# A change to a kernel

A Trainium2 kernel in Tile for eight cores. Each change is traced through the code before it is run; then its result is given, and at the end why.

## The reference

~~~python
import numpy as np
import jax
import jax.numpy as jnp
def _softmax(x, axis=-1):
    return jax.nn.softmax(x, axis=axis)
def _gelu(x):
    return jax.nn.gelu(x, approximate=True)
def _silu(x):
    return jax.nn.silu(x)
def _sigmoid(x):
    return jax.nn.sigmoid(x)
def _layernorm(x, axis=-1, eps=1e-05):
    m = jnp.mean(x, axis=axis, keepdims=True)
    v = jnp.var(x, axis=axis, keepdims=True)
    return (x - m) / jnp.sqrt(v + eps)
def _scatter_add(tgt, idx, src, axis=0):
    return tgt.at[idx].add(src)
def _segment_sum(src, seg, n):
    return jax.ops.segment_sum(src, seg, n)
kernel_name = 'mk_macaron_d1_jaxref_r4_2dcbd9'
def setup_float32(seed: int=0):
    np.random.seed(seed)
    _w = jnp.asarray
    def _L0_attn_setup():
        import jax, jax.numpy as jnp
        import numpy as np
        B, S, E, H, KVH = (2, 256, 512, 16, 4)
        D = E // H
        RATIO = H // KVH
        NEG = -1e+30
        EPS = 1e-08
        LAM_INIT = 0.8 - 0.6 * float(np.exp(-0.3 * 0))
        def _rope(t):
            d2 = t.shape[-1]
            theta = 1.0 / 10000.0 ** (jnp.arange(0, d2, 2, dtype=jnp.float32) / d2)
            ang = jnp.arange(t.shape[1], dtype=jnp.float32)[:, None] * theta[None, :]
            cos = jnp.cos(ang)[None, :, None, :]
            sin = jnp.sin(ang)[None, :, None, :]
            tr = t.reshape(*t.shape[:-1], d2 // 2, 2)
            re, im = (tr[..., 0], tr[..., 1])
            out = jnp.stack([re * cos - im * sin, re * sin + im * cos], axis=-1)
            return out.reshape(t.shape)
        key = jax.random.key(0)
        ks = jax.random.split(key, 10)
        sc = 0.02
        return {'x': jax.random.normal(ks[0], (B, S, E), jnp.float32), 'Wq': jax.random.normal(ks[1], (E, 2 * H * D), jnp.float32) * sc, 'Wk': jax.random.normal(ks[2], (E, 2 * KVH * D), jnp.float32) * sc, 'Wv': jax.random.normal(ks[3], (E, KVH * D), jnp.float32) * sc, 'Wo': jax.random.normal(ks[4], (E, E), jnp.float32) * sc, 'lq1': jax.random.normal(ks[5], (H, D), jnp.float32) * 0.1, 'lq2': jax.random.normal(ks[6], (H, D), jnp.float32) * 0.1, 'lk1': jax.random.normal(ks[7], (H, D), jnp.float32) * 0.1, 'lk2': jax.random.normal(ks[8], (H, D), jnp.float32) * 0.1, 'rms_w': jnp.ones((D,), jnp.float32)}
    _L0_attn_in = _L0_attn_setup()
    def _L0_ffn_setup():
        import jax, jax.numpy as jnp
        import numpy as np
        NUM_EXPERTS = 16
        C = 1.0
        key = jax.random.key(0)
        k1, k2, k3 = jax.random.split(key, 3)
        b, s, h = (4, 512, 512)
        return {'x': jax.random.normal(k1, (b, s, h), dtype=jnp.float32), 'router_w': jax.random.normal(k2, (h, NUM_EXPERTS), dtype=jnp.float32) * 0.02, 'router_b': jnp.zeros((NUM_EXPERTS,), dtype=jnp.float32), 'expert_w': jax.random.normal(k3, (h, h), dtype=jnp.float32) * 0.02, 'expert_b': jnp.zeros((h,), dtype=jnp.float32)}
    _L0_ffn_in = _L0_ffn_setup()
    _d = {'L0_attn_x': _L0_attn_in['x'], 'L0_attn_Wq': _L0_attn_in['Wq'], 'L0_attn_Wk': _L0_attn_in['Wk'], 'L0_attn_Wv': _L0_attn_in['Wv'], 'L0_attn_Wo': _L0_attn_in['Wo'], 'L0_attn_lq1': _L0_attn_in['lq1'], 'L0_attn_lq2': _L0_attn_in['lq2'], 'L0_attn_lk1': _L0_attn_in['lk1'], 'L0_attn_lk2': _L0_attn_in['lk2'], 'L0_attn_rms_w': _L0_attn_in['rms_w'], 'L0_ffn_router_w': _L0_ffn_in['router_w'], 'L0_ffn_router_b': _L0_ffn_in['router_b'], 'L0_ffn_expert_w': _L0_ffn_in['expert_w'], 'L0_ffn_expert_b': _L0_ffn_in['expert_b']}
    _x0 = _d['L0_attn_x']
    _d['L0_attn_x'] = jax.random.normal(jax.random.fold_in(jax.random.key(0), 1), (8, 512, 512), dtype=_x0.dtype)
    del _x0
    return _d
def reference_float32(L0_attn_x, L0_attn_Wq, L0_attn_Wk, L0_attn_Wv, L0_attn_Wo, L0_attn_lq1, L0_attn_lq2, L0_attn_lk1, L0_attn_lk2, L0_attn_rms_w, L0_ffn_router_w, L0_ffn_router_b, L0_ffn_expert_w, L0_ffn_expert_b):
    def _L0_attn_ref(x, Wq, Wk, Wv, Wo, lq1, lq2, lk1, lk2, rms_w):
        import jax, jax.numpy as jnp
        import numpy as np
        B, S, E, H, KVH = (2, 256, 512, 16, 4)
        D = E // H
        RATIO = H // KVH
        NEG = -1e+30
        EPS = 1e-08
        LAM_INIT = 0.8 - 0.6 * float(np.exp(-0.3 * 0))
        def _rope(t):
            d2 = t.shape[-1]
            theta = 1.0 / 10000.0 ** (jnp.arange(0, d2, 2, dtype=jnp.float32) / d2)
            ang = jnp.arange(t.shape[1], dtype=jnp.float32)[:, None] * theta[None, :]
            cos = jnp.cos(ang)[None, :, None, :]
            sin = jnp.sin(ang)[None, :, None, :]
            tr = t.reshape(*t.shape[:-1], d2 // 2, 2)
            re, im = (tr[..., 0], tr[..., 1])
            out = jnp.stack([re * cos - im * sin, re * sin + im * cos], axis=-1)
            return out.reshape(t.shape)
        b, s, _ = x.shape
        q = (x @ Wq).reshape(b, s, H, 2 * D)
        k = (x @ Wk).reshape(b, s, KVH, 2 * D)
        v = (x @ Wv).reshape(b, s, KVH, D)
        q = _rope(q)
        k = _rope(k)
        k = jnp.repeat(k, RATIO, axis=2)
        v = jnp.repeat(v, RATIO, axis=2)
        qd = q.reshape(b, s, H, 2, D)
        kd = k.reshape(b, s, H, 2, D)
        energy = jnp.einsum('bqhad,bkhad->bahqk', qd, kd)
        causal = jnp.triu(jnp.ones((s, s), dtype=bool), 1)
        energy = jnp.where(causal, NEG, energy)
        scores = jax.nn.softmax(energy / np.sqrt(D), axis=-1)
        lam = (jnp.exp(jnp.sum(lq1 * lk1, -1)) - jnp.exp(jnp.sum(lq2 * lk2, -1)) + LAM_INIT)[None, :, None, None]
        diff = scores[:, 0] - lam * scores[:, 1]
        diff = jnp.where(causal, NEG, diff)
        diff = jax.nn.softmax(diff, axis=-1)
        att = jnp.einsum('bhqv,bvhd->bqhd', diff, v)
        att = att * jax.lax.rsqrt(jnp.mean(att * att, axis=-1, keepdims=True) + EPS) * rms_w
        att = att * (1.0 - LAM_INIT)
        return att.reshape(b, s, E) @ Wo
    def _L0_ffn_ref(x, router_w, router_b, expert_w, expert_b):
        import jax, jax.numpy as jnp
        import numpy as np
        NUM_EXPERTS = 16
        C = 1.0
        b, s, h = x.shape
        bs = b * s
        k = min(int(bs * C / NUM_EXPERTS), bs)
        xf = x.reshape(bs, h)
        logits = xf @ router_w + router_b
        S = jax.nn.softmax(logits, axis=-1)
        G, idx = jax.lax.top_k(S.T, k)
        tokens = xf[idx]
        out = jnp.einsum('ekh,hd->ekd', tokens, expert_w) + expert_b
        weighted = G[..., None] * out
        y = jnp.zeros((bs, h), dtype=x.dtype).at[idx.reshape(-1)].add(weighted.reshape(-1, h))
        return y.reshape(b, s, h)
    x = L0_attn_x
    x = x + 0.5 * _L0_ffn_ref(_layernorm(x, axis=-1), L0_ffn_router_w, L0_ffn_router_b, L0_ffn_expert_w, L0_ffn_expert_b)
    x = x + _L0_attn_ref(_layernorm(x, axis=-1), L0_attn_Wq, L0_attn_Wk, L0_attn_Wv, L0_attn_Wo, L0_attn_lq1, L0_attn_lq2, L0_attn_lk1, L0_attn_lk2, L0_attn_rms_w)
    x = x + 0.5 * _L0_ffn_ref(_layernorm(x, axis=-1), L0_ffn_router_w, L0_ffn_router_b, L0_ffn_expert_w, L0_ffn_expert_b)
    return x
_drawn_inputs = setup_float32
def setup_float32(seed=0):
    import zlib
    import numpy as np
    out = dict(_drawn_inputs(seed))
    spreads = {'L0_attn_rms_w': (1.0, 0.2), 'L0_ffn_router_b': (0.0, 0.8), 'L0_ffn_expert_b': (0.0, 0.1)}
    factors = {'L0_attn_Wq': 8.0,
     'L0_attn_Wk': 8.0,
     'L0_attn_lq1': 8.0,
     'L0_attn_lq2': 8.0,
     'L0_attn_lk1': 8.0,
     'L0_attn_lk2': 8.0}
    for name, (base, spread) in spreads.items():
        noise = np.random.default_rng([zlib.crc32(name.encode()), seed]).standard_normal(out[name].shape)
        drawn = base * np.exp(spread * noise) if base else spread * noise
        out[name] = jnp.asarray(drawn.astype(out[name].dtype))
    for name, factor in factors.items():
        out[name] = (out[name] * factor).astype(out[name].dtype)
    return out
def setup_inputs():
    return {k: jnp.asarray(v).astype(jnp.bfloat16) for k, v in setup_float32(0).items()}
def reference(**inputs):
    out = reference_float32(**{k: v.astype(jnp.float32) for k, v in inputs.items()})
    return jax.tree.map(lambda v: v.astype(jnp.bfloat16), out)
~~~

## The kernel

This version passes the check below. Parts that the changes do not touch are left out, as marked.

~~~python
import contextlib
import numpy as np
import ml_dtypes
import concourse.tile as tile
import concourse.bass as bass
from concourse import mybir
F32 = mybir.dt.float32
F16 = mybir.dt.float16
BF16 = mybir.dt.bfloat16
I32 = mybir.dt.int32
ALU = mybir.AluOpType
ACTF = mybir.ActivationFunctionType
AX = mybir.AxisListType
B, S, E, H, KVH, D = 8, 512, 512, 16, 4, 32
NE = 16
LAM_INIT = 0.8 - 0.6 * float(np.exp(-0.3 * 0))
NEG = -1e30
RG = [list(range(8))]
def input_shard_spec():
    return {"L0_attn_x": (("core_a", "core_b", "hbm"), None, None)}
def _consts():
    p = np.arange(128)
    ident = np.eye(128, dtype=np.float32)
    sel32 = (p[:, None] % 32 == p[None, :] % 32).astype(np.float32)
    m32 = np.where(np.arange(32)[None, :] > (p[:, None] % 32), NEG, 0.0).astype(np.float32)
    ones = np.ones((128, 128), np.float32)
    mk = np.zeros((128, 4, 128), np.float32)
# ... lines 28 to 33 left out
    for scale in (1.0,):
# ... lines 35 to 61 left out
    m32f = m32
# ... lines 63 to 68 left out
def kernel(tc, ins, outs):
# ... lines 70 to 79 left out
    with contextlib.ExitStack() as es:
        P1 = es.enter_context(tc.sbuf_pool(name="persist", bufs=1))
        W = es.enter_context(tc.sbuf_pool(name="work", bufs=2))
        WE = es.enter_context(tc.sbuf_pool(name="workee", bufs=3))
        W4 = es.enter_context(tc.sbuf_pool(name="work4", bufs=4))
        PE_ = es.enter_context(tc.psum_pool(name="pse", bufs=4))
        PD = es.enter_context(tc.psum_pool(name="psd", bufs=2))
        PM = es.enter_context(tc.psum_pool(name="psm", bufs=1))
        cb = P1.tile([128, cb_np.shape[1]], BF16, name="cb")
        nc.sync.dma_start(out=cb[:], in_=cb_d[:])
        x_sb = P1.tile([128, 4, 512], BF16, name="x_sb")
        for t in range(4):
            (nc.scalar if t % 2 else nc.sync).dma_start(out=x_sb[:, t, :], in_=x_in[0][128 * t:128 * t + 128, :])
        rw = P1.tile([128, 4, 16], BF16, name="rw")
        nc.scalar.dma_start(out=rw[:], in_=ins["L0_ffn_router_w"].rearrange("(c p) n -> p c n", p=128))
        rb = P1.tile([1, 16], BF16, name="rb")
        nc.scalar.dma_start(out=rb[:], in_=ins["L0_ffn_router_b"].rearrange("(o n) -> o n", o=1))
        cf = P1.tile([128, cf_np.shape[1]], F32, name="cf")
        nc.sync.dma_start(out=cf[:], in_=cf_d[:])
        be = P1.tile([1, 512], BF16, name="be")
        nc.scalar.dma_start(out=be[:], in_=ins["L0_ffn_expert_b"].rearrange("(o n) -> o n", o=1))
        We = P1.tile([128, 4, 512], BF16, name="We")
        nc.sync.dma_start(out=We[:], in_=ins["L0_ffn_expert_w"].rearrange("(c p) n -> p c n", p=128))
        ci = P1.tile([128, 8], I32, name="ci")
        nc.scalar.dma_start(out=ci[:], in_=ci_d[:])
        c16 = P1.tile([128, 16], F16, name="c16")
        nc.scalar.dma_start(out=c16[:], in_=c16_d[:])
        lq = P1.tile([16, 4, 32], BF16, name="lq")
        for i, nm in enumerate(["lq1", "lk1", "lq2", "lk2"]):
            nc.scalar.dma_start(out=lq[:, i, :], in_=ins["L0_attn_" + nm][:, :])
        Wk = P1.tile([128, 4, 256], BF16, name="Wk")
        nc.sync.dma_start(out=Wk[:], in_=ins["L0_attn_Wk"].rearrange("(c p) n -> p c n", p=128))
        Wq = P1.tile([128, 4, 1024], BF16, name="Wq")
        nc.sync.dma_start(out=Wq[:], in_=ins["L0_attn_Wq"].rearrange("(c p) n -> p c n", p=128))
        Wv = P1.tile([128, 4, 128], BF16, name="Wv")
        nc.sync.dma_start(out=Wv[:], in_=ins["L0_attn_Wv"].rearrange("(c p) n -> p c n", p=128))
        rope = P1.tile([128, 4, 512], F32, name="rope")
        nc.sync.dma_start(out=rope[:], in_=rope_d[:].rearrange("p (a n) -> p a n", a=4))
        Wo = P1.tile([128, 4, 512], BF16, name="Wo")
        rmsw = P1.tile([128, 1], BF16, name="rmsw")
# ... lines 120 to 123 left out
        ident = cb[:, 0:128]
        ones = cb[:, 128:256]
        sel32 = cb[:, 256:384]
        m32 = cb[:, 384:416]
        mk = cb[:, 416:928].rearrange("p (j k) -> p j k", j=4)
# ... lines 129 to 135 left out
        m32f = cf[:, 662:694]
        mhalf = cf[:, 694:758]
        state = {}
        def weight_prep():
            csr_ps = PM.tile([128, 16], F32, name="csr_ps", tag="mm")
            for c in range(4):
                nc.tensor.matmul(csr_ps[:], ones, rw[:, c, :], start=(c == 0), stop=(c == 3))
            rb_ps = PM.tile([128, 16], F32, name="rb_ps", tag="mm")
            nc.tensor.matmul(rb_ps[:], ones[0:1, :], rb[:], start=True, stop=True)
            csr = P1.tile([128, 16], F32, name="csr")
            nc.vector.tensor_scalar(out=csr[:], in0=csr_ps[:], scalar1=-1.0, scalar2=None, op0=ALU.mult)
            rbb = P1.tile([128, 16], F32, name="rbb")
            nc.vector.tensor_copy(rbb[:], rb_ps[:])
            state["csr"], state["rbb"] = csr, rbb
        def weight_prep2():
            ce_ps = PM.tile([128, 512], F32, name="ce_ps", tag="mm")
            for c in range(4):
                nc.tensor.matmul(ce_ps[:], ones, We[:, c, :], start=(c == 0), stop=(c == 3))
            Wec = P1.tile([128, 4, 512], BF16, name="Wec")
            for c in range(4):
                nc.vector.scalar_tensor_tensor(out=Wec[:, c, :], in0=ce_ps[:], scalar=-1.0 / 512, in1=We[:, c, :], op0=ALU.mult, op1=ALU.add)
            be_ps = PM.tile([128, 512], F32, name="be_ps", tag="mm")
            nc.tensor.matmul(be_ps[:], ones[0:1, :], be[:], start=True, stop=True)
            beh = P1.tile([128, 512], F32, name="beh")
            nc.scalar.mul(beh[:], be_ps[:], 0.5)
            state["Wec"], state["beh"] = Wec, beh
        def attn_prep():
            Wqp = P1.tile([128, 4, 2, 2, 4, 128], BF16, name="Wqp", tag="big")
            Wkp = P1.tile([128, 4, 2, 2, 128], BF16, name="Wkp")
# ... lines 165 to 176 left out
            ropek = P1.tile([128, 4, 512], F32, name="ropek")
            for i in range(4):
                nc.gpsimd.tensor_scalar(out=ropek[:, i, :], in0=rope[:, i, :], scalar1=float(1.0 / np.sqrt(D)), scalar2=None, op0=ALU.mult)
            rmsws = P1.tile([128, 1], F32, name="rmsws")
            nc.gpsimd.tensor_scalar(out=rmsws[:], in0=rmsw[:], scalar1=float(1.0 - LAM_INIT), scalar2=None, op0=ALU.mult)
            lp = W.tile([16, 2, 32], F32, name="lp")
            nc.gpsimd.tensor_mul(lp[:, 0, :], lq[:, 0, :], lq[:, 1, :])
            nc.gpsimd.tensor_mul(lp[:, 1, :], lq[:, 2, :], lq[:, 3, :])
            ls = W.tile([16, 2], F32, name="ls")
            nc.vector.tensor_reduce(out=ls[:], in_=lp[:], axis=AX.X, op=ALU.add)
            le = W.tile([16, 2], F32, name="le")
            nc.scalar.activation(le[:], ls[:], ACTF.Exp)
            lamh = W.tile([16, 1], F32, name="lamh")
            nc.vector.scalar_tensor_tensor(out=lamh[:], in0=le[:, 0:1], scalar=LAM_INIT, in1=le[:, 1:2], op0=ALU.add, op1=ALU.subtract)
            lamr = W.tile([16, 4], F32, name="lamr")
            nc.vector.tensor_scalar(out=lamr[:], in0=lamoh[0:16, :], scalar1=lamh[:], scalar2=None, op0=ALU.mult)
            lam_ps = PM.tile([128, 4], F32, name="lam_ps", tag="mm")
            nc.tensor.matmul(lam_ps[:], lamsel[0:16, :], lamr[:], start=True, stop=True)
            lam = P1.tile([128, 4], F32, name="lam")
            nc.vector.tensor_copy(lam[:], lam_ps[:])
            lamc = P1.tile([128, 4, 2], F32, name="lamc")
# ... lines 198 to 200 left out
            vt = P1.tile([128, 4, 4, 33], BF16, name="vt")
            nc.gpsimd.memset(vt[:], 1.0)
            kz = P1.tile([128, 4, 2, 512], BF16, name="kz")
# ... lines 204 to 206 left out
        def stats(tag):
            st = P1.tile([128, 4, 6], F32, name="st" + tag)
            mv = P1.tile([128, 4, 2], F32, name="mv" + tag)
            ve = P1.tile([128, 4], F32, name="ve" + tag)
            rstd = P1.tile([128, 4], F32, name="rstd" + tag)
            def f(t, src):
                nc.vector.bn_stats(st[:, t, :], src)
                nc.vector.bn_aggr(mv[:, t, :], st[:, t, :])
                nc.gpsimd.tensor_scalar(out=ve[:, t:t + 1], in0=mv[:, t, 1:2], scalar1=1e-5, scalar2=None, op0=ALU.add)
                nc.gpsimd.tensor_tensor(out=rstd[:, t:t + 1], in0=ve[:, t:t + 1], in1=mhalf[:, 0:1], op=ALU.pow)
            return f, mv, rstd
        def transpose_tile(sb, dst, t, eng):
            tp = PM.tile([128, 4, 128], BF16, name="tp", tag="mm")
            for c in range(4):
                nc.tensor.transpose(tp[:, c, :], sb[:, c * 128:(c + 1) * 128], ident)
            if eng is nc.scalar:
                eng.copy(dst[:, :, t * 128:(t + 1) * 128], tp[:])
            else:
                eng.tensor_copy(dst[:, :, t * 128:(t + 1) * 128], tp[:])
        class FFN:
            def __init__(self, tag):
                self.tag = tag
                self.sf, self.mv, self.rstd = stats(tag)
                self.hiT = P1.tile([128, 4, 512], BF16, name="hiT" + tag, tag="hiT")
                self.loT = P1.tile([128, 4, 512], BF16, name="loT" + tag, tag="We") if tag == "f2" else None
                self.Sx = P1.tile([128, 4, 16], F32, name="Sx" + tag)
                self.ST = P1.tile([16, 512], F32, name="ST" + tag, tag="ST")
                self.y = P1.tile([128, 4, 512], F32, name="y" + tag, tag="y")
                self.rh = P1.tile([128, 4], F32, name="rh" + tag)
            def pre(self, *args):
                for _ in self.pre_steps(*args):
                    pass
            def pre_steps(self, t, src, hi, lo, eng):
                transpose_tile(hi, self.hiT, t, eng)
                yield
                if lo is not None:
                    transpose_tile(lo, self.loT, t, eng)
                yield
                self.sf(t, src)
                yield
                lg = PM.tile([128, 16], F32, name="lg", tag="mm")
                Ts = [self.hiT] + ([self.loT] if lo is not None else [])
                for i, T in enumerate(Ts):
                    for c in range(4):
                        nc.tensor.matmul(lg[:], T[:, c, t * 128:(t + 1) * 128], rw[:, c, :], start=(i == 0 and c == 0), stop=(i == len(Ts) - 1 and c == 3))
                yield
                l1 = W.tile([128, 16], F32, name="l1")
                nc.vector.scalar_tensor_tensor(out=l1[:], in0=state["csr"][:], scalar=self.mv[:, t, 0:1], in1=lg[:], op0=ALU.mult, op1=ALU.add)
                l2 = W.tile([128, 16], F32, name="l2")
                nc.vector.scalar_tensor_tensor(out=l2[:], in0=l1[:], scalar=self.rstd[:, t:t + 1], in1=state["rbb"][:], op0=ALU.mult, op1=ALU.add)
                yield
                mx = W.tile([128, 1], F32, name="lmx")
                nc.vector.tensor_reduce(out=mx[:], in_=l2[:], axis=AX.X, op=ALU.max, negate=True)
                ex = W.tile([128, 16], F32, name="lexp")
                sm = W.tile([128, 1], F32, name="lsm")
                nc.scalar.activation(ex[:], l2[:], ACTF.Exp, bias=mx[:], scale=1.0, accum_out=sm[:])
                yield
                rs = W.tile([128, 1], F32, name="lrs")
                nc.vector.reciprocal(rs[:], sm[:])
                nc.vector.tensor_scalar(out=self.Sx[:, t, :], in0=ex[:], scalar1=rs[:], scalar2=None, op0=ALU.mult)
                yield
                stp = PM.tile([16, 128], F32, name="stp", tag="mm")
                nc.tensor.transpose(stp[:], self.Sx[:, t, :], identf)
                yield
                nc.vector.tensor_copy(self.ST[:, t * 128:(t + 1) * 128], stp[:])
            def expert(self, t):
                nc.gpsimd.tensor_scalar(out=self.rh[:, t:t + 1], in0=self.rstd[:, t:t + 1], scalar1=0.5, scalar2=None, op0=ALU.mult)
                u = PM.tile([128, 512], F32, name="u", tag="mm")
                for c in range(4):
                    nc.tensor.matmul(u[:], self.hiT[:, c, t * 128:(t + 1) * 128], state["Wec"][:, c, :], start=(c == 0), stop=(c == 3))
                nc.scalar.activation(self.y[:, t, :], u[:], ACTF.Copy, scale=self.rh[:, t:t + 1])
                nc.gpsimd.tensor_tensor(out=self.y[:, t, :], in0=self.y[:, t, :], in1=state["beh"][:], op=ALU.add)
            def exchange(self):
                self.recv = P1.tile([16, 512], F32, name="recv" + self.tag, tag="recv")
                with tc.collective(replica_groups=RG, shared_outs=[self.recv[:]], sems=1) as cc:
                    (sem,) = cc.sems
                    inc = cc.remote_dma_broadcast_einops(self.recv[:], self.ST[:], remote_sem=sem, rearrange="R (S e) t -> S (R e) t")
                    cc.wait_inc(sem, inc, acquire=[self.recv[:]])
            def select(self):
                tag, recv = self.tag, self.recv
                vps = [PE_.tile([128, 512], F32, name="vps%d" % i, tag="en")[:] for i in range(2)]
                for r2 in range(2):
                    nc.tensor.matmul(vps[r2], selr[0:16, r2 * 128:(r2 + 1) * 128], recv[:], start=True, stop=True)
                vals_t = P1.tile([128, 1024], F32, name="vals" + tag, tag="vals")
# ... lines 291 to 293 left out
                NR = 7
                lo_i = P1.tile([128, NR + 1], I32, name="lo_i" + tag)
                thr_i = P1.tile([128, NR], I32, name="thr_i" + tag)
                bs_i = P1.tile([128, NR], I32, name="bs_i" + tag)
                nc.vector.memset(lo_i[:, 0:1], 0)
                for r in range(NR):
                    s = 26 - 4 * r
                    th = ci[:, 0:1] if r == 0 else thr_i[:, r:r + 1]
                    junk = P1.tile([128, 1024], BF16, name="junk")
                    cnt = W.tile([128, 1], F16, name="cnt")
# ... lines 304 to 307 left out
                    tot = PM.tile([128, 16], F32, name="tot", tag="mm")
# ... lines 309 to 311 left out
                    j2 = W.tile([128, 16], F32, name="j2")
                    idx = W.tile([128, 1], F32, name="idx")
# ... lines 314 to 321 left out
                tsel = W.tile([128, 2], F32, name="tsel")
                nc.vector.tensor_scalar(out=tsel[:], in0=ohe, scalar1=lo_i[:, NR:NR + 1].bitcast(F32), scalar2=None, op0=ALU.mult)
                tps = PM.tile([128, 2], F32, name="tps", tag="mm")
                nc.tensor.matmul(tps[:], pick, tsel[:], start=True, stop=True)
                tmine = P1.tile([128, 2], F32, name="tmine" + tag)
                nc.vector.tensor_copy(tmine[:], tps[:])
                tall = P1.tile([128, 8, 2], F32, name="tall" + tag)
# ... lines 329 to 332 left out
                ge = W.tile([128, 4, 16], F32, name="ge")
# ... lines 334 to 336 left out
                self.w = P1.tile([128, 4], F32, name="w" + tag)
# ... lines 338 to 348 left out
        x1 = P1.tile([128, 4, 512], F32, name="x1")
        sfa, mva, rstda = stats("at")
        xT = P1.tile([128, 4, 512], BF16, name="xT", tag="hiT")
        for t in range(4):
            nc.vector.scalar_tensor_tensor(out=x1[:, t, :], in0=f1.y[:, t, :], scalar=f1.w[:, t:t + 1], in1=x_sb[:, t, :], op0=ALU.mult, op1=ALU.add)
            sfa(t, x1[:, t, :])
            xn = W.tile([128, 512], BF16, name="xn")
            nc.vector.tensor_scalar(out=xn[:], in0=x1[:, t, :], scalar1=mva[:, t, 0:1], scalar2=rstda[:, t:t + 1], op0=ALU.subtract, op1=ALU.mult)
            transpose_tile(xn, xT, t, nc.scalar)
        qT = P1.tile([128, 2, 16, 4, 32], BF16, name="qT")
        kT = P1.tile([128, 2, 512], BF16, name="kT", tag="recv")
        kz = state["kz"]
        vt, Wqp, Wkp, lam = state["vt"], state["Wqp"], state["Wkp"], state["lam"]
        def proj(lhs, a, tab, dst):
            ps, sw = [PE_.tile([128, 512], F32, name="pj%d" % i, tag="en")[:] for i in range(2)]
            for c in range(4):
                nc.tensor.matmul(ps, lhs(c, 0), xT[:, c, :], start=(c == 0), stop=(c == 3))
            for c in range(4):
                nc.tensor.matmul(sw, lhs(c, 1), xT[:, c, :], start=(c == 0), stop=(c == 3))
            t1 = W.tile([128, 512], F32, name="t1")
            t2 = W.tile([128, 512], F32, name="t2")
            nc.vector.tensor_tensor(out=t1[:], in0=ps, in1=tab[:, 2 * a, :], op=ALU.mult)
            nc.vector.tensor_tensor(out=t2[:], in0=sw, in1=tab[:, 2 * a + 1, :], op=ALU.mult)
            nc.gpsimd.tensor_tensor(out=dst, in0=t1[:].rearrange("p (j q) -> p j q", q=32), in1=t2[:].rearrange("p (j q) -> p j q", q=32), op=ALU.add)
# ... lines 373 to 379 left out
        for t in range(4):
            ps = PM.tile([128, 128], F32, name="pv", tag="mm")
# ... lines 382 to 384 left out
        x2 = P1.tile([128, 4, 512], F32, name="x2", tag="Wq")
        att = P1.tile([128, 16, 4, 33], F32, name="att", tag="ropek")
        Zall = P1.tile([128, 16, 4, 2], F32, name="Zall")
        lamc = state["lamc"]
        f2 = FFN("f2")
        J = {}
        def s1(j, g):
            n = 32 * (j + 1)
            if g == 0:
                J[j] = dict(nmx=W4.tile([128, 4, 2], F32, name="nmx"), ee=WE.tile([128, 4, 2, 512], BF16, name="ee"))
            d = J[j]
            ee = d["ee"]
            if g == 0 and n % 128:
                nc.gpsimd.memset(ee[:, :, 0, n:128 * ((n + 127) // 128)], 0.0)
            en = []
            for a in range(2):
                e = PE_.tile([128, 512], F32, name="en", tag="en")
                nc.tensor.matmul(e[:, 0:n], qT[:, a, j, :, :].rearrange("p h q -> p (h q)"), kz[:, g, a, 0:n], start=True, stop=False)
                nc.tensor.matmul(e[:, n - 32:n], ident, m32, start=False, stop=True)
                en.append(e)
            for a, m in ((0, min(n, 64)), (1, n)):
                nc.vector.tensor_reduce(out=d["nmx"][:, g, a:a + 1], in_=en[a][:, 0:m], axis=AX.X, op=ALU.max, negate=True)
            for a in range(2):
                nc.scalar.activation(ee[:, g, a, 0:n], en[a][:, 0:n], ACTF.Exp, bias=d["nmx"][:, g, a:a + 1], scale=1.0, accum_out=Zall[:, j, g, a:a + 1])
        def small(j):
            d = J[j]
            ee = d["ee"]
            d["rz"] = rz = W4.tile([128, 4, 2], F32, name="rz")
            nc.vector.reciprocal(rz[:], Zall[:, j, :, :])
            nc.vector.tensor_tensor(out=rz[:], in0=lamc[:], in1=rz[:], op=ALU.mult)
            es = W.tile([128, 4, 2, 32], F32, name="es")
            nc.gpsimd.tensor_tensor(out=es[:], in0=ee[:, :, :, 0:32], in1=rz[:].unsqueeze(3).broadcast_to([128, 4, 2, 32]), op=ALU.mult)
            d["dg"] = dg = W4.tile([128, 4, 128], BF16, name="dg")
            for g in range(4):
                (nc.vector if g % 2 == 0 else nc.gpsimd).tensor_scalar(out=dg[:, g, :], in0=ident, scalar1=rz[:, g, 0:1], scalar2=None, op0=ALU.mult)
            d["ds"] = ds = W4.tile([128, 4, 32], F32, name="ds")
            nc.gpsimd.tensor_tensor(out=ds[:], in0=es[:, :, 0, :], in1=es[:, :, 1, :], op=ALU.add)
            if j == 0:
                nc.gpsimd.tensor_tensor(out=ds[:], in0=ds[:], in1=m32f.unsqueeze(1).broadcast_to([128, 4, 32]), op=ALU.add)
        def small2(j):
            d = J[j]
            rz = d["rz"]
            d["nM"] = nM = W4.tile([128, 4], F32, name="nM")
            nc.vector.tensor_reduce(out=nM[:], in_=d["ds"][:], axis=AX.X, op=ALU.max, negate=True)
            nc.vector.scalar_tensor_tensor(out=nM[:], in0=rz[:, :, 1], scalar=-1.0, in1=nM[:], op0=ALU.mult, op1=ALU.min)
        def prep_t(j, g):
            d = J[j]
            n = 32 * (j + 1)
            npad = 128 * ((n + 127) // 128)
            d["t%d" % g] = t_ = W4.tile([128, 512], BF16, name="t_")
            if npad > n:
                nc.gpsimd.memset(t_[:, n:npad], 0.0)
            nc.vector.tensor_scalar(out=t_[:, 0:n], in0=d["ee"][:, g, 1, 0:n], scalar1=d["rz"][:, g, 1:2], scalar2=d["nM"][:, g:g + 1], op0=ALU.mult, op1=ALU.add)
        def s2(j, g):
            d = J[j]
            nch = (j + 4) // 4
            ee, dg, t_ = d["ee"], d["dg"], d["t%d" % g]
            dT = PD.tile([128, 4, 128], F32, name="dT", tag="dT")
            d["PT%d" % g] = PT = W4.tile([128, 4, 128], BF16, name="PT")
            for ch in range(nch):
                last = ch == nch - 1
                nc.tensor.matmul(dT[:, ch, :], ee[:, g, 0, 128 * ch:128 * ch + 128], dg[:, g, :], start=True, stop=False)
                nc.tensor.matmul(dT[:, ch, :], t_[:, 128 * ch:128 * ch + 128], ident, start=False, stop=not last)
                if last:
                    nc.tensor.matmul(dT[:, ch, :], mk[:, j % 4, :], ident, start=False, stop=True)
            nc.scalar.activation(PT[:, 0:nch, :], dT[:, 0:nch, :], ACTF.Exp)
        def s2b(j, g):
            d = J[j]
            nch = (j + 4) // 4
            PT = d["PT%d" % g]
            if g == 0:
                d["att"] = PM.tile([128, 4, 33], F32, name="att_ps", tag="at", bufs=1)
            for ch in range(nch):
                nc.tensor.matmul(d["att"][:, g, :], PT[:, ch, :], vt[:, ch, g, :], start=(ch == 0), stop=(ch == nch - 1))
        def slow1(j, g):
            n = 32 * (j + 1)
            if g == 0:
                J[j] = dict(nmx=W4.tile([128, 4, 2], F32, name="nmx"), Z=W4.tile([128, 4, 2], F32, name="Z"), ee=[])
            d = J[j]
            if g == 0:
                d["eej"] = WE.tile([128, 4, 2, 512], BF16, name="ee")
            ee = d["eej"][:, g]
            tiles = [PE_.tile([128, 512], F32, name="en", tag="en")[:, 0:n] for a in range(2)]
            for a in range(2):
                nc.tensor.matmul(tiles[a], qT[:, a, j, :, :].rearrange("p h q -> p (h q)"), kz[:, g, a, 0:n], start=True, stop=False)
                nc.tensor.matmul(tiles[a][:, n - 32:n], ident, m32, start=False, stop=True)
            for a in range(2):
                nc.vector.tensor_reduce(out=d["nmx"][:, g, a:a + 1], in_=tiles[a], axis=AX.X, op=ALU.max, negate=True)
            for a in range(2):
                nc.scalar.activation(ee[:, a, 0:n], tiles[a], ACTF.Exp, bias=d["nmx"][:, g, a:a + 1], scale=1.0, accum_out=d["Z"][:, g, a:a + 1])
            nc.gpsimd.tensor_tensor(out=ee[:, 0, n - 32:n], in0=ee[:, 0, n - 32:n], in1=m32f, op=ALU.add)
            d["ee"].append(ee)
        def slow_small(j):
            d = J[j]
            Z = d["Z"]
            d["rz"] = rz = W4.tile([128, 4, 2], F32, name="rz")
            nc.vector.reciprocal(rz[:], Z[:])
            d["c"] = c_ = W4.tile([128, 4], F32, name="cc_")
            zl = W4.tile([128, 4], F32, name="zl")
            nc.gpsimd.tensor_tensor(out=zl[:], in0=Z[:, :, 0], in1=lam[:], op=ALU.mult)
            nc.gpsimd.tensor_tensor(out=c_[:], in0=zl[:], in1=rz[:, :, 1], op=ALU.mult)
            d["M"] = W4.tile([128, 4], F32, name="M")
            d["att"] = PM.tile([128, 4, 33], F32, name="att_ps", tag="at", bufs=1)
        def slow2(j, g):
# ... lines 489 to 493 left out
            if gi == 0:
                d["dT"] = PD.tile([128, 2, 4, 128], BF16, name="dT", tag="dT")
                d["PT"] = W.tile([128, 2, 4, 128], BF16, name="PTs", tag="xn")
            dT, PT, ee, M, rz = d["dT"], d["PT"], d["ee"][g], d["M"], d["rz"]
            dd = W.tile([128, 512], BF16, name="dd", tag="t1")
            e1c = W.tile([128, 512], BF16, name="e1c", tag="t2")
# ... lines 500 to 502 left out
            dn = W.tile([128, 512], BF16, name="dn", tag="t1")
# ... lines 504 to 508 left out
            if gi == 1:
                nc.scalar.activation(PT[:, :, 0:nch, :], dT[:, :, 0:nch, :], ACTF.Exp)
                for k in range(2):
                    gg = g - 1 + k
                    for ch in range(nch):
                        nc.tensor.matmul(d["att"][:, gg, :], PT[:, k, ch, :], vt[:, ch, gg, :], start=(ch == 0), stop=(ch == nch - 1))
        def s3(j):
            nc.vector.tensor_copy(att[:, j, :, :], J[j]["att"][:])
            del J[j]
            yield
            if j % 4 != 3:
                return
            t = j // 4
            av = att[:, 4 * t:4 * t + 4, :, :]
            sq = W.tile([128, 4, 4, 32], F32, name="sq", tag="t1")
            nc.gpsimd.tensor_tensor(out=sq[:], in0=av[:, :, :, 0:32], in1=av[:, :, :, 0:32], op=ALU.mult)
            yield
            ss = W.tile([128, 4, 4], F32, name="ss")
            nc.vector.tensor_reduce(out=ss[:], in_=sq[:], axis=AX.X, op=ALU.add)
            z2 = W.tile([128, 4, 4], F32, name="z2")
            nc.gpsimd.tensor_tensor(out=z2[:], in0=av[:, :, :, 32], in1=av[:, :, :, 32], op=ALU.mult)
            nc.vector.scalar_tensor_tensor(out=ss[:], in0=z2[:], scalar=1e-8 * 32, in1=ss[:], op0=ALU.mult, op1=ALU.add)
            nc.gpsimd.tensor_scalar(out=ss[:], in0=ss[:], scalar1=1.0 / 32, scalar2=None, op0=ALU.mult)
            nc.gpsimd.tensor_tensor(out=ss[:], in0=ss[:], in1=mhalf[:, 0:16].rearrange("p (a b) -> p a b", a=4), op=ALU.pow)
            yield
            an = W.tile([128, 4, 4, 32], BF16, name="an")
            nc.vector.tensor_tensor(out=an[:], in0=av[:, :, :, 0:32], in1=ss[:].unsqueeze(3).broadcast_to([128, 4, 4, 32]), op=ALU.mult)
            yield
            aT = PM.tile([128, 4, 4, 32], BF16, name="aT", tag="mm")
            for jj in range(4):
                nc.tensor.transpose(aT[:, jj, :, :].rearrange("p h q -> p (h q)"), an[:, jj, :, :].rearrange("p g d -> p (g d)"), ident)
            yield
            aTs = W.tile([128, 4, 4, 32], BF16, name="aTs")
            nc.vector.tensor_scalar(out=aTs[:].rearrange("p h j q -> p j h q"), in0=aT[:], scalar1=state["rmsws"][:], scalar2=None, op0=ALU.mult)
            yield
            op = PM.tile([128, 512], F32, name="op", tag="mm")
            for h in range(4):
                nc.tensor.matmul(op[:], aTs[:, h, :, :].rearrange("p j q -> p (j q)"), Wo[:, h, :], start=(h == 0), stop=(h == 3))
            yield
            nc.vector.tensor_tensor(out=x2[:, t, :], in0=op[:], in1=x1[:, t, :], op=ALU.add)
            hi = W.tile([128, 512], BF16, name="hi")
            nc.scalar.copy(hi[:], x2[:, t, :])
            lo = W.tile([128, 512], BF16, name="lo")
            nc.gpsimd.tensor_tensor(out=lo[:], in0=x2[:, t, :], in1=hi[:], op=ALU.subtract)
            yield
            yield from f2.pre_steps(t, x2[:, t, :], hi, lo, nc.vector)
            yield
            f2.expert(t)
        wait_small, wait_small2, wait_s2, wait_av, tails = [], [], [], [], []
        def slot(k=1):
            if wait_s2:
                jg = wait_s2.pop(0)
                s2(*jg)
            else:
                jg = None
            if wait_av:
                j, g = wait_av.pop(0)
                s2b(j, g)
                if g == 3:
                    tails.append(s3(j))
                    next(tails[-1])
            if jg:
                wait_av.append(jg)
            if wait_small2:
                j = wait_small2.pop(0)
                small2(j)
                wait_s2.extend((j, g) for g in range(4))
            if wait_small and wait_small[0][1] <= 0:
                j = wait_small.pop(0)[0]
                small(j)
                wait_small2.append(j)
            for w in wait_small:
                w[1] -= 1
            if wait_s2:
                prep_t(*wait_s2[0])
            for _ in range(k):
                if tails and next(tails[0], "end") == "end":
                    tails.pop(0)
        ET = mybir.EngineType
        with tc.manual_schedule(engines={ET.PE, ET.Activation, ET.DVE, ET.Pool}):
            for j in range(16):
                for g in range(4):
                    s1(j, g)
                    slot()
                    if g == 3:
                        wait_small.append([j, 1])
            while wait_small or wait_small2 or wait_s2 or wait_av or tails:
                slot(2)
        ok1 = W.tile([128, 128], F32, name="ok1")
        zf = Zall[:].rearrange("p a b c -> p (a b c)")
        nc.vector.tensor_scalar(out=ok1[:], in0=zf, scalar1=1e-30, scalar2=None, op0=ALU.is_ge)
        okc = W.tile([128, 2], F32, name="okc")
# ... lines 601 to 604 left out
        ok2 = W.tile([128, 2, 16, 4], F32, name="ok2")
# ... lines 606 to 609 left out
        okp = PM.tile([1, 2], F32, name="okp", tag="mm")
        nc.tensor.matmul(okp[:], onecol, okc[:], start=True, stop=True)
        oks = W.tile([1, 1], F32, name="oks")
        nc.vector.tensor_reduce(out=oks[:], in_=okp[:], axis=AX.X, op=ALU.add)
        bad = W.tile([1, 1], I32, name="bad")
# ... lines 615 to 630 left out
        x3 = P1.tile([128, 4, 512], BF16, name="x3", tag="x_sb")
        for t in range(4):
            nc.vector.scalar_tensor_tensor(out=x3[:, t, :], in0=f2.y[:, t, :], scalar=f2.w[:, t:t + 1], in1=x2[:, t, :], op0=ALU.mult, op1=ALU.add)
        every = P1.tile([128, 8, 2048], BF16, name="every", tag="big")
# ... lines 635 to 642 left out
~~~

## The check

Each version is built for the chip and then run in the instruction-level simulator with its race detector on. The run must end, and the outputs must be finite and agree with the reference within bounds. A version can fail by a data race, a semaphore race, a deadlock, NaN or inf, wrong values, a read of memory that it has not written, or a refusal by the build. The simulator fills memory that was never written with NaN and refuses most reads of bytes that still belong to an earlier tile. Tile gives a tile its slot at its first write; tiles of one tag take their slots in the order in which the code first writes them, while other ready work may be reordered; a deadlock over slots is found when the kernel is built. The race detector takes semaphore waits and drains, with what follows from them, as order. Queue order serves between TensorE's matmuls and transposes, except in the row-tile case below; on another engine it does not order a compute instruction's write after an earlier compute instruction's read, whatever the distance. It also counts as data races, when nothing orders them, two engines on one PSUM bank and 32-partition quadrant, reads included; two matmuls from different row tiles of one tiling mode into one bank and quadrant; and two Pool instructions in which different Q7 cores both read or both write the same 16 partitions, the cores being counted from each operand's start partition. A wait on an engine's compute instruction covers its earlier compute instructions. Most reads of SBUF or PSUM bytes last written under another tensor's name are refused, padding included.

## Change 1, to the kernel above

~~~diff
--- before.py
+++ after.py
@@ -80,7 +80,6 @@
     with contextlib.ExitStack() as es:
         P1 = es.enter_context(tc.sbuf_pool(name="persist", bufs=1))
         W = es.enter_context(tc.sbuf_pool(name="work", bufs=2))
-        WE = es.enter_context(tc.sbuf_pool(name="workee", bufs=3))
         W4 = es.enter_context(tc.sbuf_pool(name="work4", bufs=4))
         PE_ = es.enter_context(tc.psum_pool(name="pse", bufs=4))
         PD = es.enter_context(tc.psum_pool(name="psd", bufs=2))
@@ -388,81 +387,97 @@
         lamc = state["lamc"]
         f2 = FFN("f2")
         J = {}
-        def s1(j, g):
+        eeb = P1.tile([128, 16384], BF16, name="eeb", tag="big")
+        def ee_view(j):
+            if j >= 8:
+                o = ((15 - j) % 4) * 4096
+                return eeb[:, o:o + 4096].rearrange("p (g a n) -> p g a n", g=4, a=2)
+            return eeb[:, j * 2048:(j + 1) * 2048].rearrange("p (g a n) -> p g a n", g=4, a=2)
+        def units(j):
+            k = 4 if j < 4 else 2 if j < 8 else 1
+            return [list(range(g, g + k)) for g in range(0, 4, k)]
+        def s1(j, gs):
             n = 32 * (j + 1)
-            if g == 0:
-                J[j] = dict(nmx=W4.tile([128, 4, 2], F32, name="nmx"), ee=WE.tile([128, 4, 2, 512], BF16, name="ee"))
+            k = len(gs)
+            g0 = gs[0]
+            if g0 == 0:
+                J[j] = dict(nmx=W4.tile([128, 4, 2], F32, name="nmxf", bufs=8), ee=ee_view(j))
             d = J[j]
             ee = d["ee"]
-            if g == 0 and n % 128:
+            if g0 == 0 and n % 128:
                 nc.gpsimd.memset(ee[:, :, 0, n:128 * ((n + 127) // 128)], 0.0)
             en = []
             for a in range(2):
-                e = PE_.tile([128, 512], F32, name="en", tag="en")
-                nc.tensor.matmul(e[:, 0:n], qT[:, a, j, :, :].rearrange("p h q -> p (h q)"), kz[:, g, a, 0:n], start=True, stop=False)
-                nc.tensor.matmul(e[:, n - 32:n], ident, m32, start=False, stop=True)
+                e = PE_.tile([128, k, 512 // k], F32, name="en", tag="en")
+                for i, g in enumerate(gs):
+                    nc.tensor.matmul(e[:, i, 0:n], qT[:, a, j, :, :].rearrange("p h q -> p (h q)"), kz[:, g, a, 0:n], start=True, stop=False)
+                    nc.tensor.matmul(e[:, i, n - 32:n], ident, m32, start=False, stop=True)
                 en.append(e)
             for a, m in ((0, min(n, 64)), (1, n)):
-                nc.vector.tensor_reduce(out=d["nmx"][:, g, a:a + 1], in_=en[a][:, 0:m], axis=AX.X, op=ALU.max, negate=True)
+                nc.vector.tensor_reduce(out=d["nmx"][:, g0:g0 + k, a], in_=en[a][:, :, 0:m], axis=AX.X, op=ALU.max, negate=True)
             for a in range(2):
-                nc.scalar.activation(ee[:, g, a, 0:n], en[a][:, 0:n], ACTF.Exp, bias=d["nmx"][:, g, a:a + 1], scale=1.0, accum_out=Zall[:, j, g, a:a + 1])
+                for i, g in enumerate(gs):
+                    nc.scalar.activation(ee[:, g, a, 0:n], en[a][:, i, 0:n], ACTF.Exp, bias=d["nmx"][:, g, a:a + 1], scale=1.0, accum_out=Zall[:, j, g, a:a + 1])
         def small(j):
             d = J[j]
             ee = d["ee"]
-            d["rz"] = rz = W4.tile([128, 4, 2], F32, name="rz")
+            d["rz"] = rz = W4.tile([128, 4, 2], F32, name="rzf", bufs=8)
             nc.vector.reciprocal(rz[:], Zall[:, j, :, :])
             nc.vector.tensor_tensor(out=rz[:], in0=lamc[:], in1=rz[:], op=ALU.mult)
-            es = W.tile([128, 4, 2, 32], F32, name="es")
-            nc.gpsimd.tensor_tensor(out=es[:], in0=ee[:, :, :, 0:32], in1=rz[:].unsqueeze(3).broadcast_to([128, 4, 2, 32]), op=ALU.mult)
             d["dg"] = dg = W4.tile([128, 4, 128], BF16, name="dg")
             for g in range(4):
-                (nc.vector if g % 2 == 0 else nc.gpsimd).tensor_scalar(out=dg[:, g, :], in0=ident, scalar1=rz[:, g, 0:1], scalar2=None, op0=ALU.mult)
-            d["ds"] = ds = W4.tile([128, 4, 32], F32, name="ds")
-            nc.gpsimd.tensor_tensor(out=ds[:], in0=es[:, :, 0, :], in1=es[:, :, 1, :], op=ALU.add)
+                nc.gpsimd.tensor_scalar(out=dg[:, g, :], in0=ident, scalar1=rz[:, g, 0:1], scalar2=None, op0=ALU.mult)
+            es = W.tile([128, 4, 2, 32], F32, name="es")
+            nc.vector.tensor_tensor(out=es[:], in0=ee[:, :, :, 0:32], in1=rz[:].unsqueeze(3).broadcast_to([128, 4, 2, 32]), op=ALU.mult)
+            ds = W.tile([128, 4, 32], F32, name="ds")
+            nc.vector.tensor_tensor(out=ds[:], in0=es[:, :, 0, :], in1=es[:, :, 1, :], op=ALU.add)
             if j == 0:
-                nc.gpsimd.tensor_tensor(out=ds[:], in0=ds[:], in1=m32f.unsqueeze(1).broadcast_to([128, 4, 32]), op=ALU.add)
-        def small2(j):
-            d = J[j]
-            rz = d["rz"]
-            d["nM"] = nM = W4.tile([128, 4], F32, name="nM")
-            nc.vector.tensor_reduce(out=nM[:], in_=d["ds"][:], axis=AX.X, op=ALU.max, negate=True)
+                nc.vector.tensor_tensor(out=ds[:], in0=ds[:], in1=m32f.unsqueeze(1).broadcast_to([128, 4, 32]), op=ALU.add)
+            d["nM"] = nM = W4.tile([128, 4], F32, name="nMf", bufs=8)
+            nc.vector.tensor_reduce(out=nM[:], in_=ds[:], axis=AX.X, op=ALU.max, negate=True)
             nc.vector.scalar_tensor_tensor(out=nM[:], in0=rz[:, :, 1], scalar=-1.0, in1=nM[:], op0=ALU.mult, op1=ALU.min)
-        def prep_t(j, g):
+        def prep_t(j, gs):
             d = J[j]
             n = 32 * (j + 1)
             npad = 128 * ((n + 127) // 128)
-            d["t%d" % g] = t_ = W4.tile([128, 512], BF16, name="t_")
+            k = len(gs)
+            d["t%d" % gs[0]] = t_ = W4.tile([128, k, 512 // k], BF16, name="t_")
             if npad > n:
-                nc.gpsimd.memset(t_[:, n:npad], 0.0)
-            nc.vector.tensor_scalar(out=t_[:, 0:n], in0=d["ee"][:, g, 1, 0:n], scalar1=d["rz"][:, g, 1:2], scalar2=d["nM"][:, g:g + 1], op0=ALU.mult, op1=ALU.add)
-        def s2(j, g):
+                nc.gpsimd.memset(t_[:, :, n:npad], 0.0)
+            for i, g in enumerate(gs):
+                nc.vector.tensor_scalar(out=t_[:, i, 0:n], in0=d["ee"][:, g, 1, 0:n], scalar1=d["rz"][:, g, 1:2], scalar2=d["nM"][:, g:g + 1], op0=ALU.mult, op1=ALU.add)
+        def s2(j, gs):
             d = J[j]
             nch = (j + 4) // 4
-            ee, dg, t_ = d["ee"], d["dg"], d["t%d" % g]
-            dT = PD.tile([128, 4, 128], F32, name="dT", tag="dT")
-            d["PT%d" % g] = PT = W4.tile([128, 4, 128], BF16, name="PT")
-            for ch in range(nch):
-                last = ch == nch - 1
-                nc.tensor.matmul(dT[:, ch, :], ee[:, g, 0, 128 * ch:128 * ch + 128], dg[:, g, :], start=True, stop=False)
-                nc.tensor.matmul(dT[:, ch, :], t_[:, 128 * ch:128 * ch + 128], ident, start=False, stop=not last)
-                if last:
-                    nc.tensor.matmul(dT[:, ch, :], mk[:, j % 4, :], ident, start=False, stop=True)
-            nc.scalar.activation(PT[:, 0:nch, :], dT[:, 0:nch, :], ACTF.Exp)
-        def s2b(j, g):
+            k = len(gs)
+            ee, dg, t_ = d["ee"], d["dg"], d["t%d" % gs[0]]
+            dT = PD.tile([128, k, 4 // k, 128], F32, name="dT", tag="dT")
+            d["PT%d" % gs[0]] = PT = W4.tile([128, k, 4 // k, 128], BF16, name="PT")
+            for i, g in enumerate(gs):
+                for ch in range(nch):
+                    last = ch == nch - 1
+                    cs = slice(128 * ch, 128 * ch + 128)
+                    nc.tensor.matmul(dT[:, i, ch, :], ee[:, g, 0, cs], dg[:, g, :], start=True, stop=False)
+                    nc.tensor.matmul(dT[:, i, ch, :], t_[:, i, cs], ident, start=False, stop=not last)
+                    if last:
+                        nc.tensor.matmul(dT[:, i, ch, :], mk[:, j % 4, :], ident, start=False, stop=True)
+            nc.scalar.activation(PT[:, :, 0:nch, :], dT[:, :, 0:nch, :], ACTF.Exp)
+        def s2b(j, gs):
             d = J[j]
             nch = (j + 4) // 4
-            PT = d["PT%d" % g]
-            if g == 0:
+            PT = d["PT%d" % gs[0]]
+            if gs[0] == 0:
                 d["att"] = PM.tile([128, 4, 33], F32, name="att_ps", tag="at", bufs=1)
-            for ch in range(nch):
-                nc.tensor.matmul(d["att"][:, g, :], PT[:, ch, :], vt[:, ch, g, :], start=(ch == 0), stop=(ch == nch - 1))
+            for i, g in enumerate(gs):
+                for ch in range(nch):
+                    nc.tensor.matmul(d["att"][:, g, :], PT[:, i, ch, :], vt[:, ch, g, :], start=(ch == 0), stop=(ch == nch - 1))
         def slow1(j, g):
             n = 32 * (j + 1)
             if g == 0:
                 J[j] = dict(nmx=W4.tile([128, 4, 2], F32, name="nmx"), Z=W4.tile([128, 4, 2], F32, name="Z"), ee=[])
             d = J[j]
             if g == 0:
-                d["eej"] = WE.tile([128, 4, 2, 512], BF16, name="ee")
+                d["eej"] = ee_view(j)
             ee = d["eej"][:, g]
             tiles = [PE_.tile([128, 512], F32, name="en", tag="en")[:, 0:n] for a in range(2)]
             for a in range(2):
@@ -512,27 +527,34 @@
                     gg = g - 1 + k
                     for ch in range(nch):
                         nc.tensor.matmul(d["att"][:, gg, :], PT[:, k, ch, :], vt[:, ch, gg, :], start=(ch == 0), stop=(ch == nch - 1))
+        T = {}
         def s3(j):
-            nc.vector.tensor_copy(att[:, j, :, :], J[j]["att"][:])
+            t = j // 4
+            av = att[:, j, :, :]
+            nc.vector.tensor_copy(av, J[j]["att"][:])
             del J[j]
-            yield
-            if j % 4 != 3:
+            if t not in T:
+                T[t] = [W.tile([128, 4, 4, 32], BF16, name="an"), 0]
+            T[t][1] += 1
+            done = T[t][1] == 4
+            an = T[t][0]
+            yield
+            sq = W4.tile([128, 4, 32], F32, name="sq")
+            nc.gpsimd.tensor_tensor(out=sq[:], in0=av[:, :, 0:32], in1=av[:, :, 0:32], op=ALU.mult)
+            z2 = W4.tile([128, 4], F32, name="z2")
+            nc.gpsimd.tensor_tensor(out=z2[:], in0=av[:, :, 32], in1=av[:, :, 32], op=ALU.mult)
+            yield
+            ss = W4.tile([128, 4], F32, name="ss")
+            nc.vector.tensor_reduce(out=ss[:], in_=sq[:], axis=AX.X, op=ALU.add)
+            nc.vector.tensor_scalar(out=z2[:], in0=z2[:], scalar1=1e-8, scalar2=None, op0=ALU.mult)
+            nc.vector.scalar_tensor_tensor(out=ss[:], in0=ss[:], scalar=1.0 / 32, in1=z2[:], op0=ALU.mult, op1=ALU.add)
+            yield
+            nc.gpsimd.tensor_tensor(out=ss[:], in0=ss[:], in1=mhalf[:, 0:4], op=ALU.pow)
+            yield
+            nc.vector.tensor_tensor(out=an[:, j % 4], in0=av[:, :, 0:32], in1=ss[:].unsqueeze(2).broadcast_to([128, 4, 32]), op=ALU.mult)
+            if not done:
                 return
-            t = j // 4
-            av = att[:, 4 * t:4 * t + 4, :, :]
-            sq = W.tile([128, 4, 4, 32], F32, name="sq", tag="t1")
-            nc.gpsimd.tensor_tensor(out=sq[:], in0=av[:, :, :, 0:32], in1=av[:, :, :, 0:32], op=ALU.mult)
-            yield
-            ss = W.tile([128, 4, 4], F32, name="ss")
-            nc.vector.tensor_reduce(out=ss[:], in_=sq[:], axis=AX.X, op=ALU.add)
-            z2 = W.tile([128, 4, 4], F32, name="z2")
-            nc.gpsimd.tensor_tensor(out=z2[:], in0=av[:, :, :, 32], in1=av[:, :, :, 32], op=ALU.mult)
-            nc.vector.scalar_tensor_tensor(out=ss[:], in0=z2[:], scalar=1e-8 * 32, in1=ss[:], op0=ALU.mult, op1=ALU.add)
-            nc.gpsimd.tensor_scalar(out=ss[:], in0=ss[:], scalar1=1.0 / 32, scalar2=None, op0=ALU.mult)
-            nc.gpsimd.tensor_tensor(out=ss[:], in0=ss[:], in1=mhalf[:, 0:16].rearrange("p (a b) -> p a b", a=4), op=ALU.pow)
-            yield
-            an = W.tile([128, 4, 4, 32], BF16, name="an")
-            nc.vector.tensor_tensor(out=an[:], in0=av[:, :, :, 0:32], in1=ss[:].unsqueeze(3).broadcast_to([128, 4, 4, 32]), op=ALU.mult)
+            del T[t]
             yield
             aT = PM.tile([128, 4, 4, 32], BF16, name="aT", tag="mm")
             for jj in range(4):
@@ -554,7 +576,7 @@
             yield from f2.pre_steps(t, x2[:, t, :], hi, lo, nc.vector)
             yield
             f2.expert(t)
-        wait_small, wait_small2, wait_s2, wait_av, tails = [], [], [], [], []
+        wait_small, wait_s2, wait_av, tails = [], [], [], []
         def slot(k=1):
             if wait_s2:
                 jg = wait_s2.pop(0)
@@ -562,21 +584,17 @@
             else:
                 jg = None
             if wait_av:
-                j, g = wait_av.pop(0)
-                s2b(j, g)
-                if g == 3:
+                j, gs = wait_av.pop(0)
+                s2b(j, gs)
+                if gs[-1] == 3:
                     tails.append(s3(j))
                     next(tails[-1])
             if jg:
                 wait_av.append(jg)
-            if wait_small2:
-                j = wait_small2.pop(0)
-                small2(j)
-                wait_s2.extend((j, g) for g in range(4))
             if wait_small and wait_small[0][1] <= 0:
                 j = wait_small.pop(0)[0]
                 small(j)
-                wait_small2.append(j)
+                wait_s2.extend((j, u) for u in units(j))
             for w in wait_small:
                 w[1] -= 1
             if wait_s2:
@@ -586,14 +604,14 @@
                     tails.pop(0)
         ET = mybir.EngineType
         with tc.manual_schedule(engines={ET.PE, ET.Activation, ET.DVE, ET.Pool}):
-            for j in range(16):
-                for g in range(4):
-                    s1(j, g)
+            for j in reversed(range(16)):
+                for u in units(j):
+                    s1(j, u)
                     slot()
-                    if g == 3:
-                        wait_small.append([j, 1])
-            while wait_small or wait_small2 or wait_s2 or wait_av or tails:
-                slot(2)
+                    if u[-1] == 3:
+                        wait_small.append([j, 0])
+            while wait_small or wait_s2 or wait_av or tails:
+                slot(3)
         ok1 = W.tile([128, 128], F32, name="ok1")
         zf = Zall[:].rearrange("p a b c -> p (a b c)")
         nc.vector.tensor_scalar(out=ok1[:], in0=zf, scalar1=1e-30, scalar2=None, op0=ALU.is_ge)
~~~

### Trace

1. Hunks in order.
 - Pool `WE` (three 8 KiB `ee` buffers) goes.
 - `eeb`, [128, 16384] BF16, tag "big", arrives, with `ee_view(j)` and `units(j)`.
 - `s1`, `prep_t`, `s2`, `s2b` take a list of groups; PSUM tiles become [128, k, 512//k]; tags `nmxf`, `rzf`, `nMf` get 8 buffers.
 - `small` absorbs `small2`; its `es`/`ds` work moves from Pool to DVE, all `dg` to Pool.
 - `slow1` takes `ee_view(j)`.
 - `s3` normalises per j and gathers four j in `T[t]`.
 - `slot` loses `wait_small2`; j runs 15 down to 0; `wait_small` gets `[j, 0]`; the drain uses `slot(3)`.

2. Space and the slot of "big". `eeb` is 16384 × 2 = 32 KiB, and `every` in the same tag is 8 × 2048 × 2 = 32 KiB, so the tag does not grow, while `WE` frees 24 KiB. First writes run `Wqp`, then `eeb` in `s1(15)`, then `every`. The last printed mention of `Wqp` is its unpacking from `state` before `s1`, so no cycle shows.

3. Unit shapes. j=0..3 give one unit of four, n ≤ 128, `e` [128,4,128]. j=4..7 give two units of two, n ≤ 256, `e` [128,2,256]. j=8..15 give single groups, n ≤ 512. Every `e` is 2 KiB, one bank. Does `start=True` for the next i harm the previous group's sum? The Trainium skill's PSUM page says `first_mm` clears bits over the whole bank, not data. The code finishes both matmuls of i before i+1 starts, and for `dT` all two or three matmuls of a chunk before the next chunk. Closed by the loop nesting.

4. `ee_view` by numbers. j=15: 0..4095; 14: 4096..; 13: 8192..; 12: 12288..; 11: 0..; 10: 4096..; 9: 8192..12287; 8: (15-8)%4 = 3, so 12288..16383. For j<8: 7: 14336..16383; 6: 12288..14335; 5: 10240..; 4: 8192..; 3: 6144..; and so on down to 0. Among j<8 the areas are disjoint. Shared areas are 15/11, 14/10, 13/9, 12/8, then 8 with 7 and 6, 9 with 5 and 4, 10 with 3 and 2, 11 with 1 and 0. The question is whether each old view is read for the last time, in program order, before its area is rewritten.

5. First trips. After `s1(15,[3])` and its slot, `[15,0]` is appended. The slot after `s1(14,[0])` runs `small(15)`, queues four units and runs `prep_t(15,[0])`. The next four slots run `s2(15,[0])` to `s2(15,[3])`, the last after `s1(13,[0])`. `s1(11,...)` comes eight slots later, so the 15/11 reuse is safe. The same lag serves 14/10, 13/9 and 12/8.

6. Middle trip, 8 to 7. `[8,0]` is appended after the slot of `s1(8,[3])`. The loop then runs `s1(7,[0,1])` first, and only afterwards the slot with `small(8)`. In view 8 group g starts at 12288 + 1024g, with a=1 at +512. In view 7 group g starts at 14336 + 512g, with a=1 at +256. `s1(7,[0,1])` therefore writes 14336..15359, which is exactly group 2 of view 8: both a halves. `activation(ee[:, g, a, 0:n], ...)` with n=256 fills all of it. `small(8)`, `prep_t(8,[2])` and `s2(8,[2])` read it later.

7. The slots that follow. After `s1(7,[0,1])`: `s2(9,[3])`, `small(8)`, `prep_t(8,[0])`. After `s1(7,[2,3])`, which writes 15360..16383 = group 3 of view 8: `s2(8,[0])`, `prep_t(8,[1])`. Then `s1(6,[0,1])`, whose memset writes `ee[:, :, 0, 224:256]`, for instance 13536..13567 inside view 8's group 1, a=0 (keys 224..255). Only afterwards does `s2(8,[1])` read that. So j=8 has groups 2 and 3 replaced and part of group 1 zeroed.

8. Could dependence tracking save this? It orders accesses as the code issues them. The j=7 write precedes the j=8 read in the code, so the read is made to follow the write, and it gets j=7's exponentials. There is no race and no foreign tile name, since all bytes are `eeb`; every byte read has been written.

9. What the foreign numbers do. `e0` is `exp(en - max over the first min(n,64) columns)`, so it may far exceed 1; only division by its own row's `Zall` bounds it. For j=8, g=2, `rz` comes from j=8's own `Zall`, while `ee` comes from j=7, g=0 and g=1. Weights Wq and Wk are enlarged 8 times: std 0.16, so q and k entries have std near 3.6, a 32-term product near 74, and after 1/sqrt(32) near 13. Over 256 keys a row maximum often lies 5 to 20 above the maximum of its first 64, so `e0` can be e^10 while `Z` of the other row is near 1. `nM` is taken from columns 0..31, where foreign a=0 values are at most 1, and from `-rz`; neither cancels thousands. `t_` can lower a column only where its own foreign value is large. Among 128 rows and 256 columns, some sum in `dT` passes about 88, the limit of fp32 exp. `ACTF.Exp` into `PT` then gives inf.

10. Onward. `s2b` multiplies inf by `vt` entries of both signs, so `d["att"]` holds inf or NaN, which `s3(8)` copies to `att`, and then `an`, `aT`, `op`, `x2`. The `ok1`/`ok2`/`bad` test might lead to the slow path; most of its deciding lines 601 to 630 are left out. A repair there would come only after the non-finite values had appeared.

11. The 9/5 and 9/4 pairs: `s2(9,[3])` runs in the slot of `s1(7,[0,1])`, before `s1(5)`. Views 10 and 11 are read out earlier still. Only view 8 is hit.

12. Buffers in the tail. `dg` has four: `small(1)`, in the slot of `s1(0)`, reuses the buffer of j=5, whose last `s2(5,[2,3])` was in the slot of `s1(1)`. `small(0)` in the first drain slot follows `s2(4,[2,3])` of that same slot. It fits. `nmxf`, `rzf` and `nMf` have eight for about six live j.

13. `s3` arithmetic: ss/32 + 1e-8·z2 equals the old (ss + 32e-8·z2)/32. `an[:, j % 4]` keeps the j order within t although j descends, and the fourth arrival releases the transpose. PSUM operands are on DVE, PE and ACT only; Pool's `dg` work reads SBUF. Those are legal.

14. Weighing. The premature overwrite of view 8 holds on every schedule, as it lies in the issue order. Its likeliest first sign is overflow of the exp in `s2(8,[2])`. Should all sums stay finite, rows 256..287 would simply have wrong attention. The remaining way to pass is a slow path that recomputes everything with no complaint about the inf before it. The forecast is non-finite values.

Verdict before the run: it produces NaN or inf (chance of passing: 8 in 100).

### Result

The version produced NaN or inf.

~~~text
concourse.bass_interp.WorkerFailure: Worker process crashed during simulation: 1 (exit code 1), 2 (exit code 1), 3 (exit code 1), 4 (exit code 1), 5 (exit code 1), 6 (exit code 1), 7 (exit code 1), 8 (exit code 1)
Worker 1 raised bass_rust.NonfiniteError: dt.float32@dT_1956_set:[[512, 128], [1, 384]]_acted has 201 nonfinite elements, 0.408935546875%
(The other workers' errors are in this exception's `raised`, and on stderr.)
~~~

## Trying a fix

Steps 4 to 9 found this fault. The width 384 in `dT_1956` is three chunks, which fits j=8; its 201 nonfinite elements are the overflow from view 8 overwritten by view 7. A repair must give `s1(7)` an area already read out; reversing the small views does so.

~~~diff
--- before.py
+++ after.py
@@ -393,5 +393,5 @@
                 o = ((15 - j) % 4) * 4096
                 return eeb[:, o:o + 4096].rearrange("p (g a n) -> p g a n", g=4, a=2)
-            return eeb[:, j * 2048:(j + 1) * 2048].rearrange("p (g a n) -> p g a n", g=4, a=2)
+            return eeb[:, (7 - j) * 2048:(8 - j) * 2048].rearrange("p (g a n) -> p g a n", g=4, a=2)
         def units(j):
             k = 4 if j < 4 else 2 if j < 8 else 1
~~~

Views 7 and 6 now take the area of j=11, 5 and 4 that of 10, 3 and 2 that of 9, 1 and 0 that of 8. `s2(8,[3])` runs in the slot of `s1(5,[0,1])`, well before `s1(1)`; views 11, 10 and 9 are also read out before their areas are rewritten. Space is unchanged. The left-out slow path and a second fault in the reordered tails remain risks, but the printed buffer counts fit. Chance of passing: 85 in 100.

The patched version passed the check.

The run confirms that giving `s1(7)` another area removes the non-finite values, and that the whole change passes with that one line altered; the patched version was not run on a chip. It cures the fault: the views are laid out anew, with no wait added and no part of the change given up. `slow1` takes the same views, but its calls are left out, so no run is shown to have tested that path.

## Why change 1 failed

The rule is the code's own: `small`, `prep_t` and `s2` must read a view of `eeb` before a later `s1` rewrites its columns. Tracking cannot supply this, since it keeps the order in which the code issues the accesses. Before the change each j had its own `ee` tile from `WE`, and a later j could take the slot only after the last use of the earlier tile.

A chip would compute the same wrong attention in this path; whether the left-out fallback rescues it is not shown (not run).

The trace in hindsight. Step 6 decided it, with step 7 confirming the slot order. Recounting the areas, the slots and the buffer reuse of step 12 bears them out. Step 9's size estimate was partly a guess: the scale of `lamc` is set in left-out lines, so "neither cancels thousands" was not provable; the nonfinite count settles that overflow occurs. The width 384 alone fits j=8 to j=11, all of which have three chunks; it is the recount of the areas that leaves only j=8. Step 10's slow path rested on left-out lines and remains open, because the failing run stopped at the exp. The patched version keeps everything else in the change, so `units`, the buffer counts and the new `s3` pass together in the simulator.

To carry over. When per-iteration tiles become hand-laid views of one tile and the loop runs backwards, list each view's columns and check that the last read of the old view is issued before the first write of every overlapping one, above all where the view size changes.
